# A change to a kernel

A Trainium2 kernel in raw Bass. Each change is traced through the code before it is run; then its result is given, and at the end why.

## The inputs

From the reference program:

~~~python
kernel_name = 'mk_adaln_d1_jaxref_r8_c98aa2'
~~~

The reference program's inputs, by name, type and shape:

~~~text
L0_attn_x: float32 [2, 2048, 128]
L0_attn_a_param: float32 [128]
L0_attn_w_in: float32 [8, 16, 16]
L0_attn_w_a: float32 [8, 16, 16]
L0_ffn_rw1: float32 [128, 512]
L0_ffn_rb1: float32 [512]
L0_ffn_rw2: float32 [512, 8]
L0_ffn_rb2: float32 [8]
L0_ffn_w1: float32 [8, 128, 512]
L0_ffn_b1: float32 [8, 512]
L0_ffn_w2: float32 [8, 512, 128]
L0_ffn_b2: float32 [8, 128]
L0_c: float32 [2, 128]
L0_wmod: float32 [128, 768]
~~~

## The kernel

This version passes the check below. Parts that the changes do not touch are left out, as marked.

~~~python
from contextlib import ExitStack
import concourse.bass as bass
from concourse import mybir
ALU = mybir.AluOpType
ACT = mybir.ActivationFunctionType
AX = mybir.AxisListType
F32 = mybir.dt.float32
BF16 = mybir.dt.bfloat16
F16 = mybir.dt.float16
I32 = mybir.dt.int32
U32 = mybir.dt.uint32
P = 128
EPS = 1e-5
GATE_FLOOR = 0.25
def adaln_block(nc, x, a_param, w_in, w_a, rw1, rb1, rw2, rb2, w1, b1, w2, b2, c, wmod, out):
    B, T, D = x.shape
    NH, HB, _ = w_in.shape
    HID = rw1.shape[1]
    NE = rw2.shape[1]
    TOK = B * T
    NT = TOK // P
    GT = 4
    G = GT * P
    NG = TOK // G
    GPB = NG // B
    HC = HID // P
    TOPK = 2
    HALVES = 2
    SL = HALVES * P
    REG = TOK + SL
    ROW = D + 2
    WE = HID + HC
    W2E = HC * D + 1
    U = 12
    EARLY = (GPB * G * TOPK - NE * (SL - 1)) // SL + 1
    MID = EARLY + (GPB * G * TOPK + NE * (SL - 1)) // SL - EARLY
    TILES = (TOPK * TOK + NE * (SL - 1)) // SL
    KT = TOK // SL
    LATE = TILES - EARLY
    NENT = 2 * NE
    assert D == P and HC == GT and B == 2 and NG == 8 and TILES >= 3 * U and EARLY == 9 and MID == 23
    x_t = x.rearrange("b (n p) d -> p (b n) d", p=P)
    out_t = out.rearrange("b (n p) d -> p (b n) d", p=P)
    with ExitStack() as ctx:
        def sb(name, shape, dt=F32):
            return ctx.enter_context(nc.sbuf_tensor(name, shape, dt))
# ... lines 47 to 49 left out
            return ctx.enter_context(nc.semaphore(name))
        sorted_rows = nc.dram_tensor("sorted_rows", [NE * REG + SL, ROW], F32)
        expert_out = nc.dram_tensor("expert_out", [TOPK * TOK, D], F32)
        xs = sb("xs", [P, NT, D])
        wx_bd = sb("wx_bd", [P, P])
# ... lines 55 to 60 stand in the diff
        NSB = HC + NE * HC + NE
        small = sb("small", [NSA, P])
        smallb = sb("smallb", [NSB, P])
        smallT = sb("smallT", [P, NSA])
        smallbT = sb("smallbT", [P, NSB])
        cT = smallT[:, 0:B]
        apar = smallT[:, B:B + 1]
        rb1_s = smallbT[:, 0:HC]
        b1_c = smallbT[:, HC:NSB - NE].rearrange("p (e h) -> p e h", h=HC)
        b2_c = smallbT[:, NSB - NE:NSB].unsqueeze(2)
# ... lines 71 to 75 left out
        gac = sb("gac", [P, 3, B])
        sbB = sb("sbB", [P, B, D])
        cbB = sb("cbB", [P, B, D])
        gbB = sb("gbB", [P, B, D])
        gbS = sb("gbS", [P, B, D])
# ... lines 81 to 87 stand in the diff
        ve1 = sb("ve1", [P, NT])
        rs1 = sb("rs1", [P, NT])
        st2 = sb("st2", [P, NT, 6])
        mv2 = sb("mv2", [P, NT, 2])
        ve2 = sb("ve2", [P, NT])
        rs2 = sb("rs2", [P, NT])
        shared = sb("shared", [P, U * SL])
        xn = shared[:, 0:2 * GT * D].rearrange("p (r j d) -> p r j d", r=2, d=D)
        ta = shared[:, 2 * G:4 * G].rearrange("p (r t) -> p r t", r=2)
        wmod_s = shared[:, 4 * G:4 * G + 6 * D]
        csil_b = shared[:, 4 * G + 6 * D:4 * G + 6 * D + B * P].rearrange("p (b t) -> p b t", b=B)
        yo = shared[:, :].rearrange("p (u n d) -> p u n d", u=U, d=D)
        hT = sb("hT", [P, TOK])
        tx = sb("tx", [P, TOK])
        av = sb("av", [P, TOK])
        qv = sb("qv", [P, TOK])
        yv = hT
        rows = sb("rows", [P, NT, TOPK, ROW])
        h2T = sb("h2T", [P, 2, G])
        hr = [z[:, 0:HC * G].rearrange("p (h t) -> p h t", h=HC) for z in (av, qv)]
# ... lines 108 to 114 stand in the diff
        mk = sb("mk", [P, 2, TOPK, GT, NE])
# ... lines 116 to 123 stand in the diff
        padr = sb("padr", [P, HALVES, ROW])
        kthr = sb("kthr", [1, NE, 2, KT])
        tauf = sb("tauf", [1, LATE])
        taus = sb("taus", [1, 2, LATE])
        taus2 = sb("taus2", [1, 2, LATE])
        one = sb("one", [1, NENT])
        cmpk = sb("cmpk", [1, NE, 2, KT])
# ... lines 131 to 142 left out
        pad_i = sb("pad_i", [1, NE], I32)
        xr = tx[:, 0:U * HALVES * ROW].rearrange("p (u n r) -> p u n r", u=U, n=HALVES)
        hsT = hT[:, 0:2 * HC * SL].rearrange("p (r h t) -> p r h t", r=2, h=HC)
# ... lines 146 to 149 left out
        y01 = [z[:, h * GPB * G + i * TOPK * G:h * GPB * G + (i + 1) * TOPK * G]
               .rearrange("p (k n d) -> p k n d", k=TOPK, d=D)
               for h in range(B) for z in (av, qv) for i in range(GPB // TOPK)]
        bank = [ps(f"bank{i}", [P, 512]) for i in range(8)]
        def sems(*names):
            return [sem(n) for n in names]
        s_x = sems(*(f"s_x{g}" for g in range(NG)))
        s_small, s_smallb, s_turnb, s_colsb, s_csb = sems("s_small", "s_smallb", "s_turnb", "s_colsb", "s_csb")
        s_wmod, s_wc, s_rw, s_w1, s_w2 = sems("s_wmod", "s_wc", "s_rw", "s_w1", "s_w2")
        s_zero, s_ident, s_const, s_wsel, s_wbd, s_turned, s_cols, s_absa, s_ecs, s_esp, s_cs = sems(
            "s_zero", "s_ident", "s_const", "s_wsel", "s_wbd", "s_turned", "s_cols", "s_absa", "s_ecs",
            "s_esp", "s_cs")
        s_modc, s_modb, s_modok, s_softp, s_modrow, s_dve = sems(
            "s_modc", "s_modb", "s_modok", "s_softp", "s_modrow", "s_dve")
# ... lines 164 to 172 stand in the diff
        s_xr = sems(*(f"s_xr{i}" for i in range(U)))
        s_txp, s_xT, s_w1t, s_w2t, s_l1, s_hs, s_l2, s_yT_e, s_yturn, s_yo, s_fin = sems(
            "s_txp", "s_xT", "s_w1t", "s_w2t", "s_l1", "s_hs", "s_l2", "s_yT_e", "s_yturn", "s_yo", "s_fin")
        s_out = sem("s_out")
        s_sc = sems(*(f"s_sc{i}" for i in range(U)))
        s_y01 = sems(*(f"s_y01_{g}" for g in range(NG)))
        rows_i = rows[:, :, :, :].bitcast(I32)
# ... lines 180 to 189 stand in the diff
            return slice(g * G, (g + 1) * G)
        def tiles(g):
            return slice(g * GT, (g + 1) * GT)
        PLAN = {
# ... lines 194 to 206 stand in the diff
                stats1:0 setup:0 norm1:0 setup2:0 soft:0 colsb:0 mods:0 stats1:1 csilb:0 stats1:2 norm1:1 stats1:3
                norm1:2 input:0 norm1:3 stats1:4 scan:0 norm1:4 stats1:5 input:1 resid:0 rowsA:0 input:2 norm1:5
                norm2:0 scan:1 input:3 scan:2 resid:1 scan:3 norm2:1 resid:2 consts:0 stats1:6 resid:3 norm2:2 top2:0
                norm1:6 place:0 input:4 input:5 scan:4 norm2:3 top2:1 stats1:7 place:1 resid:4 scan:5 norm1:7 top2:2
                norm2:4 resid:5 place:2 input:6 norm2:5 scan:6 top2:3 resid:6 place:3 input:7 table1:0 norm2:6 scan:7
                top2:4 resid:7 place:4 w1:0 norm2:7 w2:0 w1:1 xT:0 xT:1 top2:5 w1:2 place:5 table1b:0 rowsB:0 xT:2
                w2:1 w1:3 top2:6 xT:3 sc:0 place:6 w1:4 w2:2 xT:4 top2:7 w2:3 sc:1 place:7 xT:5 w1:5 sc:2 w2:4 w2:5
                xT:6 w1:6 sc:3 table2:0 xT:7 w1:7 w1:8 sc:4 w2:6 xT:8 sc:5 w2:7 w2:8 sc:6 w1:9 xT:9 xT:10 sc:7 w1:10
                xT:11 w1:11 w2:9 sc:8 w1:12 w2:10 w2:11 xT:12 sc:9""",
# ... lines 216 to 227 stand in the diff
                rstd2:3 send:0 send:1 rstd1:7 send:2 rstd2:4 send:3 rstd2:5 send:4 send:5 rstd2:6 send:6 send:7
                rstd2:7 send:8 send:9 send:10 send:11 send:12 send:13 send:14 send:15 scat:0 scat:1 scat:2 scat:3
                scat:4 scat:5 scat:6 scat:7 scat:8 scat:9 scat:10 scat:11 scat:12""",
        }
        PLAN = {engine: [(part.split(":")[0], int(part.split(":")[1])) for part in parts.split()]
# ... lines 233 to 236 left out
        READ = {"turn_x": s_hT, "turn_y": s_res, "turn_h": s_h2T}
        TURNS = [part for part in PLAN["tensor"] if part[0] in READ]
        DUAL = len([part for part in PLAN["tensor"][:PLAN["tensor"].index(("tx", 0))] if part[0] in READ])
# ... lines 240 to 242 left out
        def turn_bank(name, g):
            return bank[turn_slot(name, g)]
# ... lines 245 to 250 left out
        TILE_READ = {"tx": s_xT, "ty": s_yo}
        TILE_TURNS = [part for part in PLAN["tensor"] if part[0] in TILE_READ]
        def wait_tile_bank(pe, name, s):
            if not static(s) or (name, s) not in TILE_TURNS:
                if name == "tx":
# ... lines 256 to 287 left out
        def _(sp):
            sp.dma_start(xs[:, tiles(0), :], x_t[:, tiles(0), :]).then_inc(s_x[0], 16)
            sp.dma_start(wmod_s, wmod).then_inc(s_wmod, 16)
            for g in range(1, GPB):
# ... lines 292 to 298 stand in the diff
                sp.dma_start(w1_s[:, e * WE:e * WE + HID], w1[e]).then_inc(s_w1, 16)
                sp.dma_start(w2_s[:, e * W2E:e * W2E + HC * D].rearrange("p (c d) -> p c d", c=HC),
                             w2[e].rearrange("(c p) d -> p c d", p=P)).then_inc(s_w2, 16)
            def padding(row):
                sp.dma_start(sorted_rows[row, :].rearrange("(n p) r -> p n r", p=P),
                             padr[:, :, :]).then_inc(s_pad, 16)
            sp.wait_ge(s_const, 7)
            padding(slice(NE * REG, NE * REG + SL))
            def load(s, u):
                r = sp.value_load(tab[0:1, 0, bass.ds(s, 1)], min_val=0, max_val=NE * REG)
                if not (static(s) and s < U):
                    sp.wait_ge(s_sc[u], 16 * HALVES * (rounds(s, u) - 1))
                sp.dma_start(xr[:, u, :, :], sorted_rows[bass.ds(r, SL), :]
                             .rearrange("(n p) r -> p n r", p=P)).then_inc(s_xr[u], 16)
            def load_y(g):
                for k in range(TOPK):
                    sp.dma_start(y01[g][:, k, :, :],
                                 expert_out[k * TOK + g * G:k * TOK + (g + 1) * G, :]
                                 .rearrange("(n p) d -> p n d", p=P)).then_inc(s_y01[g], 16)
            sp.wait_ge(s_tab, 1)
            sp.wait_ge(s_disp[0], 16 * TOPK * GPB * GT)
            for s in range(EARLY):
                if s * HALVES * ROW + HALVES * ROW > GPB * G and s * HALVES * ROW <= GPB * G:
                    sp.wait_ge(s_y, NG)
                load(s, s % U)
            sp.wait_ge(s_pads, 1)
            for e in range(NE):
                padding(bass.ds(sp.value_load(pad_i[0:1, e:e + 1], min_val=e * REG, max_val=e * REG + TOK), SL))
            sp.wait_ge(s_tab, 2)
            sp.wait_ge(s_pad, 16 * (NE + 1))
            sp.wait_ge(s_disp[1], 16 * TOPK * GPB * GT)
            for s in range(EARLY, UNROLLED * U):
                load(s, s % U)
            def first_batch():
                landed(sp, MID - 1)
# ... lines 334 to 338 left out
            expert_steps(sp, load_and_y, TILES, first_batch)
            for g in range(TILES - LOOPS * U + 1, GPB):
                load_y(g)
            for g in range(GPB):
                sp.wait_ge(s_fin, g + 1)
                sp.dma_start(out_t[:, tiles(g), :], y01[g][:, 0, :, :]).then_inc(s_out, 16)
            landed(sp, TILES - 1)
            for g in range(GPB, NG):
                load_y(g)
        @block.gpsimd
        def _(pool):
# ... lines 350 to 355 stand in the diff
                p.affine_select(out=ident[:, :], in_=ident[:, :], compare_op=ALU.not_equal, fill=1.0,
                                base=0, pattern=[[-1, P]], channel_multiplier=1).then_inc(s_ident, 1)
            def blocks(_):
                pool.wait_ge(s_wc, 32)
                for w_c, w_bd in ((wx_c, wx_bd), (wa_c, wa_bd)):
                    blocks = w_bd[:, :].rearrange("p (h e) -> p h e", h=NH)
                    ins = p.affine_select(out=blocks, in_=w_c[:, :].unsqueeze(1).to_broadcast([P, NH, HB]),
# ... lines 363 to 369 left out
                                          pattern=[[HB, NH], [0, HB]], channel_multiplier=-1)
                ins.then_inc(s_wbd, 1)
            def rstd1(g):
                pool.wait_ge(s_var1, g + 1)
# ... lines 374 to 384 stand in the diff
                p.iota(iota_i[0:1, 256:256 + NE * 2 * KT], pattern=[[REG, NE], [SL - 1, 2], [SL, KT]], base=0,
                       channel_multiplier=0).then_inc(s_const, 1)
                for k in range(TOPK):
# ... lines 388 to 394 stand in the diff
                pool.wait_ge(s_var2, g + 1)
                p.tensor_tensor(rs2[:, tiles(g)], ve2[:, tiles(g)], half_neg[:, :], ALU.pow).then_inc(s_rstd2, 1)
            def dispatch(n):
                pool.wait_ge(s_slot, 2 * n // GT + 1)
                pool.wait_ge(s_dup, 2 * n // GT + 1)
                for t in (2 * n, 2 * n + 1):
                    for k in range(TOPK):
                        p.indirect_dma_start(
                            sorted_rows[:, :], bass.IndirectOffsetOnAxis(ap=sloti[:, k, t:t + 1], axis=0),
                            rows[:, t, k, :], None).then_inc(s_disp[t // (GPB * GT)], 16)
            last_row = pool.to_reg(TOPK * TOK - 1)
            def scatter(s):
                pool.wait_ge(s_yo, s + 1)
                for n in range(HALVES):
                    p.indirect_dma_start(
                        expert_out[:, :], bass.IndirectOffsetOnAxis(ap=xr_i[:, s % U, n, D + 1:D + 2], axis=0),
                        yo[:, s % U, n, :], None, bounds_check=last_row, oob_is_err=False).then_inc(s_sc[s % U], 16)
            run("gpsimd", {"ident": identity, "wsel": blocks, "rstd1": rstd1, "const": constants,
# ... lines 413 to 416 left out
        def _(act):
# ... lines 418 to 421 left out
            act.dma_start(smallb[0:HC, :], rb1.rearrange("(h p) -> h p", p=P)).then_inc(s_smallb, 16)
            act.dma_start(smallb[HC:NSB - NE, :], b1.rearrange("e (h p) -> (e h) p", p=P)).then_inc(s_smallb, 16)
# ... lines 424 to 430 left out
            def modulate(g):
# ... lines 432 to 434 left out
                b = g // GPB
                nc.scalar.activation(hT[:, cols(g)], turn_bank("turn_x", g)[:, :], ACT.Identity,
                                     bias=modc[:, 0, b:b + 1], scale=gac[:, 0, b:b + 1]).then_inc(s_hT, 1)
            def gates(g):
# ... lines 439 to 442 left out
                nc.scalar.activation(tx[:, cols(g)], bank[z][:, :], ACT.Tanh, scale=0.5)
                nc.scalar.activation(ta[:, g % 2, :], bank[z + 1][:, :], ACT.Tanh, scale=0.5).then_inc(s_ta, 1)
            def decay(g):
# ... lines 446 to 448 left out
                nc.scalar.activation(av[:, cols(g)], ta[:, g % 2, :], ACT.Exp, bias=softp[:, 6:7],
                                     scale=softp[:, 6:7])
                nc.scalar.activation(qv[:, cols(g)], ta[:, g % 2, :], ACT.Exp, bias=softp[:, 7:8],
                                     scale=softp[:, 7:8]).then_inc(s_exp, 1)
            def one_minus(g):
                act.wait_ge(s_exp, g + 1)
                nc.scalar.activation(qv[:, cols(g)], qv[:, cols(g)], ACT.Relu, bias=gac[:, 2, 0:1],
                                     scale=-0.25).then_inc(s_u, 1)
            def multiplier(g):
                act.wait_ge(s_u, g + 1)
                nc.scalar.activation(qv[:, cols(g)], qv[:, cols(g)], ACT.Sqrt).then_inc(s_m, 1)
            def router_copy(g):
                act.wait_ge(s_h2t, g + 1)
                if g >= 2:
                    act.wait_ge(s_rl1, HC * (g - 1))
                nc.scalar.copy(h2T[:, g % 2, :], turn_bank("turn_h", g)[:, :]).then_inc(s_h2T, 1)
            def duplicate(g):
                act.wait_ge(s_h2, g + 1)
                nc.scalar.copy(rows[:, tiles(g), 1, 0:D], rows[:, tiles(g), 0, 0:D]).then_inc(s_dup, 1)
            def router_silu(n):
                g, h = n // HC, n % HC
                if h == 0 and g == 0:
                    act.wait_ge(s_y, GPB)
                if h == 0 and g >= 2:
                    act.wait_ge(s_lg, g - 1)
# ... lines 474 to 479 stand in the diff
            def hidden(s, u):
                for q in range(2):
                    act.wait_ge(s_l1, 2 * s + q + 1)
                    if q == 0 and not (static(s) and s < 2):
                        act.wait_ge(s_l2, s - 1)
                    for h in (2 * q, 2 * q + 1):
                        ins = nc.scalar.activation(
                            hsT[:, u % 2, h, :], bank[4 + q][:, (h % 2) * SL:(h % 2 + 1) * SL],
                            ACT.Silu, bias=w1_t[:, u % 2, HID + h:HID + h + 1])
                    ins.then_inc(s_hs, 1)
            def bias_out(s, u):
                act.wait_ge(s_l2, s + 1)
                if not (static(s) and s < 2):
                    act.wait_ge(s_yturn, s - 1)
# ... lines 494 to 500 stand in the diff
                if not static(s) or s < TILES + 2:
                    bias_out(s - 2, (u - 2) % U)
                if not static(s) or s < TILES:
                    hidden(s, u)
            expert_steps(act, step, TILES + 2)
            for g in range(GPB, NG):
# ... lines 507 to 510 left out
        def _(dve):
            chain = [0]
            def link(ins):
                chain[0] += 1
                ins.then_inc(s_dve, 1)
                dve.wait_ge(s_dve, chain[0])
            v = nc.vector
            def stats(st, mv, ve, g, done):
# ... lines 519 to 524 left out
                v.tensor_scalar(ve[:, tiles(g)], mv[:, tiles(g), 1], EPS, None, ALU.add).then_inc(done, 1)
# ... lines 526 to 537 left out
            def setup(_):
                dve.wait_ge(s_turned, 1)
                v.tensor_copy(smallT[:, :], bank[7][:, 0:NSA]).then_inc(s_cols, 1)
                dve.wait_ge(s_cols, 1)
                v.scalar_tensor_tensor(softp[:, 0:1], apar, -1.0, apar, ALU.mult, ALU.max).then_inc(s_absa, 1)
            def silu_c(_):
                dve.wait_ge(s_ecs, 1)
                link(v.tensor_scalar(csil[:, 1, :], csil[:, 0, :], 1.0, None, ALU.add))
                link(v.reciprocal(csil[:, 2, :], csil[:, 1, :]))
                v.tensor_tensor(csil[:, 0, :], cT, csil[:, 2, :], ALU.mult).then_inc(s_cs, 1)
            def spread_c(_):
                dve.wait_ge(s_cs, 1)
                v.tensor_copy(csil_b[:, :, :], csil[:, 0, :].unsqueeze(2).to_broadcast([P, B, P])).then_inc(s_csb, 1)
            def columns_b(_):
                dve.wait_ge(s_turnb, 1)
                v.tensor_copy(smallbT[:, :], bank[7][:, 0:NSB]).then_inc(s_colsb, 1)
            def mod_columns(_):
                dve.wait_ge(s_modc, 1)
                link(v.tensor_copy(modc[:, :, :], bank[6][:, 0:6 * B].rearrange("p (i b) -> p i b", b=B)))
                v.memset(gac[:, 2, :], 0.25)
                v.tensor_scalar(gac[:, 0, :], modc[:, 1, :], 1.0, None, ALU.add).then_inc(s_modok, 1)
# ... lines 559 to 561 left out
                link(v.scalar_tensor_tensor(gac[:, 1, :], gac[:, 1, :], -1.0, modc[:, 2, :], ALU.add, ALU.mult))
            def softplus(_):
                dve.wait_ge(s_esp, 1)
                link(v.tensor_scalar(softp[:, 2:3], softp[:, 1:2], 2.0, None, ALU.add))
# ... lines 566 to 568 left out
                link(v.tensor_scalar(softp[:, 4:5], softp[:, 3:4], 1 / 17, 1 / 15, ALU.mult, ALU.add))
                for k in range(13, 0, -2):
                    link(v.tensor_scalar(softp[:, 4:5], softp[:, 4:5], softp[:, 3:4], 1 / k, ALU.mult, ALU.add))
                link(v.tensor_scalar(softp[:, 5:6], apar, 0.0, 0.5, ALU.max, ALU.mult))
                link(v.tensor_scalar(softp[:, 4:5], softp[:, 4:5], softp[:, 2:3], softp[:, 5:6], ALU.mult, ALU.add))
                v.tensor_scalar(softp[:, 6:7], softp[:, 4:5], -8.0, None, ALU.mult)
                v.tensor_scalar(softp[:, 7:8], softp[:, 4:5], -16.0, None, ALU.mult).then_inc(s_softp, 1)
            def gated_inputs(g):
                dve.wait_ge(s_ta, g + 1)
                v.scalar_tensor_tensor(tx[:, cols(g)], tx[:, cols(g)], 1.0, hT[:, cols(g)],
                                       ALU.add, ALU.mult).then_inc(s_in, 1)
            def scan(g):
                b = g // GPB
                dve.wait_ge(s_in, g + 1)
                dve.wait_ge(s_m, g + 1)
                link(v.scalar_tensor_tensor(tx[:, cols(g)], tx[:, cols(g)], gac[:, 1, b:b + 1], qv[:, cols(g)],
                                            ALU.mult, ALU.mult))
                if g % GPB:
                    dve.wait_ge(s_y, g)
                init = 0.0 if g % GPB == 0 else yv[:, g * G - 1:g * G]
                v.tensor_tensor_scan(yv[:, cols(g)], av[:, cols(g)], tx[:, cols(g)], init,
                                     ALU.mult, ALU.add).then_inc(s_y, 1)
            def residual(g):
                dve.wait_ge(s_yT, g + 1)
                v.tensor_tensor(xs[:, tiles(g), :], turn_bank("turn_y", g)[:, :].rearrange("p (n d) -> p n d", d=D),
                                xs[:, tiles(g), :], ALU.add).then_inc(s_res, 1)
                dve.wait_ge(s_res, g + 1)
            def ln2_norm(g):
                b = g // GPB
                dve.wait_ge(s_rstd2, g + 1)
                for j in range(GT):
                    t = g * GT + j
                    ins = v.scalar_tensor_tensor(rows[:, t, 0, 0:D], xs[:, t, :], mv2[:, t, 0:1], cbB[:, b, :],
                                                 ALU.subtract, ALU.mult)
                link(ins)
                for j in range(GT):
                    t = g * GT + j
                    ins = v.scalar_tensor_tensor(rows[:, t, 0, 0:D], rows[:, t, 0, 0:D], rs2[:, t:t + 1],
                                                 sbB[:, b, :], ALU.mult, ALU.add)
# ... lines 608 to 622 stand in the diff
                link(v.tensor_tensor(m, eid[:, :, :].unsqueeze(1).to_broadcast([P, TOPK, GT, NE]),
                                     bidf[:, :, :].unsqueeze(3).to_broadcast([P, TOPK, GT, NE]), ALU.is_equal))
                link(v.tensor_tensor(mboth[:, g, 1:, :], m[:, 0, :, :], m[:, 1, :, :], ALU.add))
                with nc.allow_low_precision(reason="whole numbers no larger than (NE - 1) * REG / P + NT"):
                    v.tensor_reduce(mboth[:, g + 1, 0, :], mboth[:, g, :, :].rearrange("p j e -> p e j"),
                                    AX.X, ALU.add).then_inc(s_mask, 1)
                dve.wait_ge(s_mask, g + 1)
            def place(g):
                dve.wait_ge(s_tdl, g + 1)
                v.tensor_scalar(rows[:, tiles(g), 0, D], tdl[:, g % 2, :], -0.5, 0.5, ALU.mult, ALU.add)
                v.tensor_scalar(rows[:, tiles(g), 1, D], tdl[:, g % 2, :], 0.5, 0.5, ALU.mult, ALU.add)
                dve.wait_ge(s_pos, g + 1)
                place_of = rank_bank(g).rearrange("p (j e) -> p j e", e=NE)
                for k in range(TOPK):
                    ins = v.tensor_tensor(picked[:, k, :, :], place_of, mk[:, g % 2, k, :, :], ALU.mult)
                link(ins)
                link(v.tensor_reduce(slotf[:, :, tiles(g)], picked[:, :, :, :], AX.X, ALU.add))
# ... lines 640 to 646 stand in the diff
                    v.tensor_scalar(cbB[:, b, :], m[:, D:2 * D], 1.0, None, ALU.add)
                    v.tensor_scalar(gbS[:, b, :], m[:, 2 * D:3 * D], 0.0, 2.0, ALU.is_ge, ALU.mult)
                    ins = v.tensor_copy(gbB[:, b, :], m[:, 2 * D:3 * D])
                ins.then_inc(s_modrow, 1)
                dve.wait_ge(s_modrow, 1)
            def gate_rows(_):
                link(v.scalar_tensor_tensor(gbB[:, :, :], gbB[:, :, :], -1.0, gbB[:, :, :], ALU.mult, ALU.max))
                link(v.tensor_scalar(gbB[:, :, :], gbB[:, :, :], GATE_FLOOR, None, ALU.max))
                link(v.scalar_tensor_tensor(gbB[:, :, :], gbS[:, :, :], -1.0, gbB[:, :, :], ALU.add, ALU.mult))
            def constants(_):
                dve.wait_ge(s_const, 5)
                dve.wait_ge(s_colsb, 1)
                v.tensor_copy(w2_s[:, :].rearrange("p (e w) -> p e w", e=NE)[:, :, HC * D:W2E], b2_c)
# ... lines 660 to 665 left out
                v.tensor_copy(kthr[:, :, :, :].rearrange("p e f k -> p (e f k)"), iota_i[0:1, 256:256 + NE * 2 * KT])
                v.memset(one[:, :], 1.0)
                v.memset(val1[:, 1, :], 1.0)
                v.memset(base[:, NENT:NENT + 1], float(4 * NE * REG))
# ... lines 670 to 675 stand in the diff
                residual(g)
# ... lines 677 to 683 stand in the diff
                link(v.tensor_tensor_scan(upto[:, 0:NE], one[:, 0:NE], full[:, :, 1], 0.0, ALU.mult, ALU.add))
                link(v.tensor_tensor(cmpt[:, 0:EARLY, 0:NE], tauf[:, 0:EARLY].unsqueeze(2).to_broadcast([1, EARLY, NE]),
                                     upto[:, 0:NE].unsqueeze(1).to_broadcast([1, EARLY, NE]), ALU.is_ge))
                link(v.tensor_tensor(cmpu[:, :, 0:EARLY, 0:NE],
                                     cmpt[:, 0:EARLY, 0:NE].unsqueeze(1).to_broadcast([1, 2, EARLY, NE]),
                                     val1[:, :, :].unsqueeze(2).to_broadcast([1, 2, EARLY, NE]), ALU.mult))
                link(v.tensor_reduce(tf[:, :, 0:EARLY], cmpu[:, :, 0:EARLY, 0:NE], AX.X, ALU.add))
                v.tensor_tensor(tab[:, :, 0:EARLY], tf[:, :, 0:EARLY], taus[:, :, 0:EARLY], ALU.add).then_inc(s_tab, 1)
                dve.wait_ge(s_tab, 1)
            def entries(_):
                link(v.scalar_tensor_tensor(taken[:, :], upto[:, 0:NE], -1.0, full[:, :, 1], ALU.mult, ALU.add))
                link(v.tensor_scalar(taken[:, :], taken[:, :], float(EARLY), 0.0, ALU.add, ALU.max))
                link(v.tensor_tensor(taken[:, :], taken[:, :], full[:, :, 1], ALU.min))
                v.tensor_tensor(nent[:, 0:NE], full[:, :, 0], taken[:, :], ALU.subtract)
                v.scalar_tensor_tensor(base[:, 0:NE], taken[:, :], float(SL), ereg[:, :], ALU.mult, ALU.add)
                link(v.scalar_tensor_tensor(base[:, NE:NENT], full[:, :, 0], float(SL), ereg[:, :], ALU.mult, ALU.add))
                v.tensor_scalar(taus2[:, 0, :], taus[:, 0, :], base[:, 0:1], None, ALU.add)
# ... lines 701 to 708 stand in the diff
                link(v.tensor_tensor_scan(upto[:, :], one[:, :], nent[:, :], 0.0, ALU.mult, ALU.add))
                v.scalar_tensor_tensor(val2[:, 0, :], nent[:, :], -float(SL), dbase[:, :], ALU.mult, ALU.add)
                link(v.tensor_tensor(cmpt[:, :, :], tauf[:, :].unsqueeze(2).to_broadcast([1, LATE, NENT]),
                                     upto[:, :].unsqueeze(1).to_broadcast([1, LATE, NENT]), ALU.is_ge))
                link(v.tensor_tensor(cmpu[:, :, :, :], cmpt[:, :, :].unsqueeze(1).to_broadcast([1, 2, LATE, NENT]),
                                     val2[:, :, :].unsqueeze(2).to_broadcast([1, 2, LATE, NENT]), ALU.mult))
                link(v.tensor_reduce(tf[:, :, :], cmpu[:, :, :, :], AX.X, ALU.add))
                link(v.tensor_tensor(tf[:, :, :], tf[:, :, :], taus2[:, :, :], ALU.add))
# ... lines 717 to 720 left out
            def take_x(s, u):
# ... lines 722 to 724 left out
                v.tensor_copy(xT[:, u % 2, :], bank[1][:, 0:SL]).then_inc(s_xT, 1)
# ... lines 726 to 739 left out
            def scale_y(s, u):
# ... lines 741 to 745 left out
                v.tensor_tensor(yo[:, u, :, :], bank[1][:, 0:SL].rearrange("p (n d) -> p n d", n=HALVES),
                                xr[:, u, :, D:D + 1].to_broadcast([P, HALVES, D]), ALU.mult).then_inc(s_yo, 1)
# ... lines 748 to 754 left out
            def combine(g):
                b = g // GPB
                dve.wait_ge(s_y01[g], 16 * TOPK)
                f0 = y01[g][:, 0, :, :]
                link(v.tensor_tensor(f0, f0, y01[g][:, 1, :, :], ALU.add))
                link(v.tensor_tensor(f0, f0, gbB[:, b, :].unsqueeze(1).to_broadcast([P, GT, D]), ALU.mult))
                v.tensor_tensor(f0, f0, xs[:, tiles(g), :], ALU.add).then_inc(s_fin, 1)
            def step(s, u):
# ... lines 763 to 768 left out
                if static(s) and s - LOOPS * U < GPB:
                    combine(s - LOOPS * U)
            expert_steps(dve, step, TILES + 2)
            for g in range(GPB, NG):
                combine(g)
        @block.tensor
        def _(pe):
            t = nc.tensor
            def transpose_group(dst, src):
                for j in range(GT):
                    ins = t.transpose(dst[:, j * P:(j + 1) * P], src(j), ident[:, :])
                return ins
            def small_turn(_):
                pe.wait_ge(s_ident, 1)
                pe.wait_ge(s_small, 32)
                t.transpose(bank[7][:, 0:NSA], small[:, :], ident[0:NSA, 0:NSA]).then_inc(s_turned, 1)
            def biases_turn(_):
                pe.wait_ge(s_cols, 1)
                pe.wait_ge(s_smallb, 48)
                t.transpose(bank[7][:, 0:NSB], smallb[:, :], ident[0:NSB, 0:NSB]).then_inc(s_turnb, 1)
            def modulation(_):
                pe.wait_ge(s_cs, 1)
                pe.wait_ge(s_wmod, 16)
                for i in range(6):
                    ins = t.matmul(bank[6][:, i * B:(i + 1) * B], wmod_s[:, i * D:(i + 1) * D], csil[:, 0, :],
                                   start=True, stop=True)
                ins.then_inc(s_modc, 1)
            def modulation_rows(_):
                pe.wait_ge(s_modok, 1)
                pe.wait_ge(s_csb, 1)
                pe.wait_ge(s_colsb, 1)
# ... lines 800 to 808 stand in the diff
                wait_turn_bank(pe, "turn_x", g)
                transpose_group(turn_bank("turn_x", g), lambda j: xn[:, g % 2, j, :]).then_inc(s_xnT, 1)
            def gate_products(g):
                if g == 0:
                    pe.wait_ge(s_wbd, 1)
                pe.wait_ge(s_hT, g + 1)
                if g >= 2:
                    pe.wait_ge(s_ta, g - 1 if g < GPB else g)
                z = gate_bank(g)
                t.matmul(bank[z][:, :], wx_bd[:, :], hT[:, cols(g)], start=True, stop=True)
                t.matmul(bank[z + 1][:, :], wa_bd[:, :], hT[:, cols(g)], start=True, stop=True).then_inc(s_z, 1)
            def y_transpose(g):
                pe.wait_ge(s_y, g + 1)
                wait_turn_bank(pe, "turn_y", g)
                transpose_group(turn_bank("turn_y", g),
                                lambda j: yv[:, g * G + j * P:g * G + (j + 1) * P]).then_inc(s_yT, 1)
            def h2_transpose(g):
                pe.wait_ge(s_h2, g + 1)
                wait_turn_bank(pe, "turn_h", g)
                transpose_group(turn_bank("turn_h", g), lambda j: rows[:, g * GT + j, 0, 0:D]).then_inc(s_h2t, 1)
            def router(n):
                g, h = n // HC, n % HC
                if n == 0:
                    pe.wait_ge(s_rw, 48)
                    pe.wait_ge(s_ta, GPB - 1)
                if h == 0:
                    pe.wait_ge(s_h2T, g + 1)
                if n >= 2:
                    pe.wait_ge(s_hr, n - 1)
                t.matmul(bank[2 + n % 2][:, :], rw1_s[:, h * P:(h + 1) * P], h2T[:, g % 2, :],
                         start=True, stop=True).then_inc(s_rl1, 1)
            def logits(g):
# ... lines 841 to 854 stand in the diff
                if g >= 1:
                    pe.wait_ge(s_slot, g)
                t.matmul(rank_bank(g), before[:, :], mboth[:, g, 1:, :].rearrange("p j e -> p (j e)"),
                         start=True, stop=False)
                for i in range(GT):
                    ins = t.matmul(rank_bank(g)[:, i * NE:GT * NE].rearrange("p (j e) -> p j e", e=NE), ones_h[:, :],
                                   mboth[:, g, i, :].unsqueeze(1).to_broadcast([P, GT - i, NE]),
                                   start=False, stop=(i == GT - 1))
# ... lines 863 to 870 stand in the diff
                for n in range(HALVES):
                    ins = t.transpose(bank[1][:, n * P:(n + 1) * P], xr[:, u, n, 0:D], ident[:, :])
                ins.then_inc(s_txp, 1)
            def layer1(s, u):
# ... lines 875 to 878 left out
                for h in range(HC):
                    if h % 2 == 0 and not (static(s) and s < 1):
                        pe.wait_ge(s_hs, 2 * (s - 1) + h // 2 + 1)
                    ins = t.matmul(bank[4 + h // 2][:, (h % 2) * SL:(h % 2 + 1) * SL],
# ... lines 883 to 885 left out
            def layer2(s, u):
# ... lines 887 to 892 left out
                for h in range(HC):
                    ins = t.matmul(bank[7][:, 0:SL], w2_t[:, u % 2, h * D:(h + 1) * D], hsT[:, u % 2, h, :],
                                   start=(h == 0), stop=(h == HC - 1))
                ins.then_inc(s_l2, 1)
            def turn_out(s, u):
                pe.wait_ge(s_yT_e, s + 1)
                wait_tile_bank(pe, "ty", s)
                for n in range(HALVES):
                    ins = t.transpose(bank[1][:, n * P:(n + 1) * P], yT[:, u % 2, n * P:(n + 1) * P], ident[:, :])
# ... lines 902 to 908 stand in the diff
                if not static(s) or s + 1 < TILES:
                    turn_rows(s + 1, (u + 1) % U)
                if not static(s) or s < TILES:
                    layer1(s, u)
# ... lines 913 to 937 left out
~~~

## The check

Each version is built for the chip and then run in the instruction-level simulator with its race detector on. The run must end, and the outputs must be finite and agree with the reference within bounds. A version can fail by a data race, a semaphore race, a deadlock, NaN or inf, wrong values, a read of memory that it has not written, or a refusal by the build. The simulator fills memory that was never written with NaN and refuses most reads of bytes that still belong to an earlier tile.

## Change 1, to the kernel above

~~~diff
--- before.py
+++ after.py
@@ -55,6 +55,10 @@
         wa_bd = sb("wa_bd", [P, P])
         rw1_s = sb("rw1_s", [P, HID])
         rw2_s = sb("rw2_s", [P, HC, NE])
+        rw2_q = sb("rw2_q", [P, HC, P // HC])
+        rb2_c = sb("rb2_c", [P, 1])
+        fold = sb("fold", [P, NE])
+        lgq = sb("lgq", [P, G])
         w1_s = sb("w1_s", [P, NE * WE])
         w2_s = sb("w2_s", [P, NE * W2E])
         NSA = B + 1
@@ -81,7 +85,6 @@
         ident = sb("ident", [P, P])
         before = sb("before", [P, P], F16)
         ones_h = sb("ones_h", [P, P], F16)
-        ones_row = sb("ones_row", [1, P])
         half_neg = sb("half_neg", [P, GT])
         st1 = sb("st1", [P, NT, 6])
         mv1 = sb("mv1", [P, NT, 2])
@@ -108,7 +111,6 @@
         iota_i = sb("iota_i", [P, 512], I32)
         eid = sb("eid", [P, GT, NE])
         ereg = sb("ereg", [1, NE])
-        lg = sb("lg", [P, GT, NE])
         best = sb("best", [P, GT, 8])
         bidx = sb("bidx", [P, GT, 8], U32)
         bidf = sb("bidf", [P, TOPK, GT])
@@ -116,8 +118,6 @@
         mboth = sb("mboth", [P, NG + 1, 1 + GT, NE], F16)
         dlt = sb("dlt", [P, 2, GT])
         tdl = sb("tdl", [P, 2, GT])
-        rb2_row = sb("rb2_row", [1, NE])
-        rb2_b = sb("rb2_b", [P, NE])
         picked = sb("picked", [P, TOPK, GT, NE])
         slotf = sb("slotf", [P, TOPK, NT])
         sloti = sb("sloti", [P, TOPK, NT], I32)
@@ -164,9 +164,9 @@
         s_var1, s_rstd1, s_xn, s_xnT, s_hT, s_z, s_ta, s_exp, s_u, s_m, s_y, s_yT = sems(
             "s_var1", "s_rstd1", "s_xn", "s_xnT", "s_hT", "s_z", "s_ta", "s_exp", "s_u", "s_m", "s_y", "s_yT")
         s_in = sem("s_in")
-        s_res, s_var2, s_rstd2, s_h2, s_h2t, s_h2T, s_dup, s_rl1, s_hr, s_lg, s_lgc, s_mask, s_pos = sems(
+        s_res, s_var2, s_rstd2, s_h2, s_h2t, s_h2T, s_dup, s_rl1, s_hr, s_lg, s_lgc, s_mask, s_pos, s_lp, s_lgq, s_quart = sems(
             "s_res", "s_var2", "s_rstd2", "s_h2", "s_h2t", "s_h2T", "s_dup", "s_rl1", "s_hr", "s_lg", "s_lgc",
-            "s_mask", "s_pos")
+            "s_mask", "s_pos", "s_lp", "s_lgq", "s_quart")
         s_dlt, s_tdl, s_slot, s_cnt, s_tab, s_pads, s_pad = sems(
             "s_dlt", "s_tdl", "s_slot", "s_cnt", "s_tab", "s_pads", "s_pad")
         s_disp = sems("s_disp0", "s_disp1")
@@ -180,10 +180,12 @@
         padr_i = padr[:, :, :].bitcast(I32)
         xr_i = xr.bitcast(I32)
         block = ctx.enter_context(nc.Block())
+        def logit_bank(g):
+            return bank[7 if g < GPB else 6][:, 0:GT * NE]
         def rank_bank(g):
-            return bank[7][:, 0:GT * NE] if g < GPB else bank[6][:, GT * NE:2 * GT * NE]
-        def counted():
-            return bank[6][:, 2 * GT * NE:2 * GT * NE + NE]
+            return bank[7 if g < GPB else 6][:, GT * NE:2 * GT * NE]
+        def counted(n):
+            return bank[7 - n][:, 2 * GT * NE:2 * GT * NE + NE]
         def gate_bank(g):
             return 2 + 2 * (g % 2) if g < GPB else 4
         def cols(g):
@@ -194,13 +196,13 @@
             "tensor": """
                 turnc:0 turnb:0 turn_x:0 mod:0 gates:0 turn_x:1 gates:1 turn_x:2 turn_x:3 gates:2 turn_y:0 modrow:0
                 gates:3 turn_x:4 turn_h:0 gates:4 turn_y:1 turn_x:5 router:0 turn_y:2 router:1 gates:5 router:2
-                turn_h:1 router:3 router:4 turn_y:3 logits:0 router:5 turn_h:2 router:6 router:7 rank:0 router:8
-                turn_x:6 router:9 logits:1 router:10 turn_h:3 router:11 turn_y:4 rank:1 gates:6 logits:2 router:12
-                turn_y:5 router:13 turn_x:7 router:14 rank:2 router:15 gates:7 turn_h:4 logits:3 router:16 turn_y:6
-                router:17 turn_h:5 router:18 rank:3 router:19 router:20 count:0 router:21 logits:4 router:22 turn_h:6
-                router:23 turn_y:7 router:24 router:25 rank:4 router:26 router:27 logits:5 tx:0 turn_h:7 tx:1 l1:0
-                router:28 tx:2 rank:5 l2:0 router:29 l1:1 logits:6 tx:3 router:30 l1:2 router:31 ty:0 rank:6 l2:1
-                logits:7 tx:4 l1:3 ty:1 l2:2 rank:7 tx:5 l1:4 ty:2 l2:3 tx:6 l1:5 ty:3 count:1 l2:4 tx:7 l1:6 ty:4
+                turn_h:1 router:3 router:4 turn_y:3 logits:0 fold:0 router:5 turn_h:2 router:6 router:7 rank:0 router:8
+                turn_x:6 router:9 logits:1 fold:1 router:10 turn_h:3 router:11 turn_y:4 rank:1 gates:6 logits:2 fold:2 router:12
+                turn_y:5 router:13 turn_x:7 router:14 rank:2 router:15 gates:7 turn_h:4 logits:3 fold:3 router:16 turn_y:6
+                router:17 turn_h:5 router:18 rank:3 router:19 router:20 count:0 router:21 logits:4 fold:4 router:22 turn_h:6
+                router:23 turn_y:7 router:24 router:25 rank:4 router:26 router:27 logits:5 fold:5 tx:0 turn_h:7 tx:1 l1:0
+                router:28 tx:2 rank:5 l2:0 router:29 l1:1 logits:6 fold:6 tx:3 router:30 l1:2 router:31 ty:0 rank:6 l2:1
+                logits:7 fold:7 tx:4 l1:3 ty:1 l2:2 rank:7 tx:5 l1:4 ty:2 l2:3 tx:6 l1:5 ty:3 count:1 l2:4 tx:7 l1:6 ty:4
                 l2:5 tx:8 l1:7 ty:5 l2:6 l1:8 ty:6 l2:7 tx:9 tx:10 l1:9 ty:7 l2:8 tx:11 l1:10 ty:8 l2:9 tx:12 l1:11
                 ty:9 l2:10""",
             "vector": """
@@ -216,12 +218,12 @@
             "scalar": """
                 ecs:0 esp:0 modulate:0 tanh:0 decay:0 modulate:1 clamp:0 mult:0 modulate:2 tanh:1 decay:1 clamp:1
                 modulate:3 tanh:2 decay:2 tanh:3 decay:3 mult:1 modulate:4 clamp:2 mult:2 clamp:3 copy:0 mult:3 tanh:4
-                decay:4 modulate:5 silu:0 silu:1 silu:2 copy:1 clamp:4 silu:3 mult:4 silu:4 dup:0 dup:1 tanh:5 silu:5
-                copy:2 silu:6 share:0 silu:7 decay:5 silu:8 modulate:6 silu:9 silu:10 dup:2 clamp:5 share:1 copy:3
-                silu:11 mult:5 tanh:6 decay:6 dup:3 silu:12 clamp:6 silu:13 modulate:7 share:2 silu:14 silu:15 mult:6
-                tanh:7 copy:4 dup:4 decay:7 silu:16 silu:17 share:3 copy:5 silu:18 clamp:7 silu:19 silu:20 mult:7
-                silu:21 copy:6 silu:22 silu:23 silu:24 share:4 silu:25 silu:26 copy:7 hid:0 dup:5 dup:6 silu:27
-                silu:28 share:5 hid:1 silu:29 dup:7 yb:0 silu:30 share:6 silu:31 yb:1 hid:2 hid:3 share:7 yb:2 hid:4
+                decay:4 modulate:5 silu:0 silu:1 silu:2 copy:1 clamp:4 silu:3 lgq:0 mult:4 silu:4 dup:0 dup:1 tanh:5 silu:5
+                copy:2 silu:6 share:0 silu:7 lgq:1 decay:5 silu:8 modulate:6 silu:9 silu:10 dup:2 clamp:5 share:1 copy:3
+                silu:11 lgq:2 mult:5 tanh:6 decay:6 dup:3 silu:12 clamp:6 silu:13 modulate:7 share:2 silu:14 silu:15 lgq:3 mult:6
+                tanh:7 copy:4 dup:4 decay:7 silu:16 silu:17 share:3 copy:5 silu:18 clamp:7 silu:19 lgq:4 silu:20 mult:7
+                silu:21 copy:6 silu:22 silu:23 silu:24 share:4 silu:25 lgq:5 silu:26 copy:7 hid:0 dup:5 dup:6 silu:27 lgq:6
+                silu:28 share:5 hid:1 silu:29 dup:7 yb:0 silu:30 share:6 silu:31 lgq:7 yb:1 hid:2 hid:3 share:7 yb:2 hid:4
                 yb:3 hid:5 yb:4 hid:6 yb:5 hid:7 yb:6 hid:8 yb:7 hid:9 yb:8 hid:10 yb:9 hid:11""",
             "gpsimd": """
                 ident:0 rstd1:0 const:0 wsel:0 rstd1:1 rstd1:2 rstd1:3 rstd1:4 rstd1:5 rstd2:0 rstd2:1 rstd2:2 rstd1:6
@@ -292,7 +294,8 @@
                 sp.dma_start(xs[:, tiles(g), :], x_t[:, tiles(g), :]).then_inc(s_x[g], 16)
             sp.dma_start(rw1_s[:, :], rw1).then_inc(s_rw, 16)
             sp.dma_start(rw2_s[:, :, :], rw2.rearrange("(c p) e -> p c e", p=P)).then_inc(s_rw, 16)
-            sp.dma_start(rb2_row[:, :], rb2.rearrange("(a e) -> a e", a=1)).then_inc(s_rw, 16)
+            sp.wait_ge(s_zero, 2)
+            sp.dma_start(rb2_c[0:NE, :], rb2.rearrange("(e a) -> e a", a=1)).then_inc(s_rw, 16)
             for g in range(GPB, NG):
                 sp.dma_start(xs[:, tiles(g), :], x_t[:, tiles(g), :]).then_inc(s_x[g], 16)
             for e in range(NE):
@@ -350,6 +353,7 @@
             p = nc.gpsimd
             def identity(_):
                 p.memset(ident[:, :], 0.0).then_inc(s_zero, 1)
+                p.memset(rb2_c[:, :], 0.0).then_inc(s_zero, 1)
                 p.memset(half_neg[:, :], -0.5).then_inc(s_const, 1)
                 pool.wait_ge(s_const, 1)
                 pool.wait_ge(s_zero, 1)
@@ -374,11 +378,11 @@
                 p.tensor_tensor(rs1[:, tiles(g)], ve1[:, tiles(g)], half_neg[:, :], ALU.pow).then_inc(s_rstd1, 1)
             def constants(_):
                 p.memset(before[:, :], 1.0).then_inc(s_zero, 1)
-                pool.wait_ge(s_zero, 2)
+                pool.wait_ge(s_zero, 3)
                 p.affine_select(out=before[:, :], in_=before[:, :], compare_op=ALU.is_gt, fill=0.0,
                                 base=0, pattern=[[1, P]], channel_multiplier=-1).then_inc(s_const, 1)
                 p.memset(ones_h[:, :], 1.0).then_inc(s_const, 1)
-                p.memset(ones_row[:, :], 1.0).then_inc(s_const, 1)
+                p.memset(rw2_q[:, :, :], 0.0).then_inc(s_const, 1)
                 p.iota(iota_i[:, 0:GT * NE], pattern=[[0, GT], [1, NE]], base=0, channel_multiplier=0)
                 p.iota(iota_i[0:1, 64:64 + LATE], pattern=[[1, LATE]], base=0, channel_multiplier=0)
                 p.iota(iota_i[0:1, 128:128 + LATE], pattern=[[SL, LATE]], base=0, channel_multiplier=0)
@@ -388,7 +392,7 @@
                     ins = p.iota(rows_i[:, :, k, D + 1], pattern=[[P, NT]], base=k * TOK, channel_multiplier=1)
                 ins.then_inc(s_const, 1)
                 p.memset(padr[:, :, :], 0.0).then_inc(s_zero, 1)
-                pool.wait_ge(s_zero, 3)
+                pool.wait_ge(s_zero, 4)
                 p.iota(padr_i[:, :, D + 1], pattern=[[P, HALVES]], base=TOPK * TOK,
                        channel_multiplier=1).then_inc(s_const, 1)
             def rstd2(g):
@@ -474,6 +478,11 @@
                 act.wait_ge(s_rl1, n + 1)
                 nc.scalar.activation(hr[g % 2][:, h, :], bank[2 + n % 2][:, :], ACT.Silu,
                                      bias=rb1_s[:, h:h + 1]).then_inc(s_hr, 1)
+            def gather_logits(g):
+                act.wait_ge(s_lp, g + 1)
+                if g >= 1:
+                    act.wait_ge(s_lg, g)
+                nc.scalar.activation(lgq[:, :], bank[6][:, :], ACT.Identity, bias=rb2_c[:, :]).then_inc(s_lgq, 1)
             def second_share(g):
                 act.wait_ge(s_dlt, g + 1)
                 nc.scalar.activation(tdl[:, g % 2, :], dlt[:, g % 2, :], ACT.Tanh, scale=0.5).then_inc(s_tdl, 1)
@@ -494,7 +503,7 @@
                 nc.scalar.activation(yT[:, u % 2, :], bank[7][:, 0:SL], ACT.Identity,
                                      bias=w2_t[:, u % 2, HC * D:W2E]).then_inc(s_yT_e, 1)
             run("scalar", {"ecs": exp_c, "esp": exp_a, "modulate": modulate, "tanh": gates, "decay": decay,
-                           "clamp": one_minus, "mult": multiplier, "copy": router_copy, "dup": duplicate, "silu": router_silu,
+                           "clamp": one_minus, "mult": multiplier, "copy": router_copy, "dup": duplicate, "silu": router_silu, "lgq": gather_logits,
                            "share": second_share, "hid": lambda s: hidden(s, s % U),
                            "yb": lambda s: bias_out(s, s % U)})
             def step(s, u):
@@ -608,15 +617,14 @@
                 ins.then_inc(s_h2, 1)
             def top2(g):
                 dve.wait_ge(s_lg, g + 1)
-                v.tensor_tensor(lg[:, :, :], bank[6][:, 0:GT * NE].rearrange("p (j e) -> p j e", e=NE),
-                                rb2_b[:, :].unsqueeze(1).to_broadcast([P, GT, NE]), ALU.add).then_inc(s_lgc, 1)
-                dve.wait_ge(s_lgc, g + 1)
+                lg = logit_bank(g).rearrange("p (j e) -> p j e", e=NE)
                 for j in range(GT):
                     ins = v.max(best[:, j, :], lg[:, j, :])
                 link(ins)
                 for j in range(GT):
                     ins = v.max_index(bidx[:, j, :], best[:, j, :], lg[:, j, :])
-                link(ins)
+                ins.then_inc(s_lgc, 1)
+                dve.wait_ge(s_lgc, g + 1)
                 v.tensor_tensor(dlt[:, g % 2, :], best[:, :, 1], best[:, :, 0], ALU.subtract).then_inc(s_dlt, 1)
                 link(v.tensor_copy(bidf[:, :, :], bidx[:, :, 0:TOPK].rearrange("p j k -> p k j")))
                 m = mk[:, g % 2, :, :, :]
@@ -640,7 +648,6 @@
                 v.tensor_copy(sloti[:, :, tiles(g)], slotf[:, :, tiles(g)]).then_inc(s_slot, 1)
             def mod_rows(_):
                 dve.wait_ge(s_modb, 1)
-                v.tensor_copy(rb2_b[:, :], bank[6][:, 3 * D:3 * D + NE])
                 for b in range(B):
                     m = bank[6 + b]
                     v.tensor_copy(sbB[:, b, :], m[:, 0:D])
@@ -670,6 +677,12 @@
                 link(v.memset(val2[:, 1, :], 1.0))
                 v.memset(val2[:, 1, NE - 1:NE], float(1 - NE))
                 v.memset(val2[:, 1, NENT - 1:NENT], 0.0)
+                dve.wait_ge(s_ident, 1)
+                dve.wait_ge(s_rw, 48)
+                link(v.tensor_tensor(fold[:, :], ident[:, 0:NE], ident[:, P // HC:P // HC + NE], ALU.add))
+                for h in range(2, HC):
+                    link(v.tensor_tensor(fold[:, :], fold[:, :], ident[:, h * (P // HC):h * (P // HC) + NE], ALU.add))
+                v.tensor_copy(rw2_q[:, :, 0:NE], rw2_s[:, :, :]).then_inc(s_quart, 1)
                 v.tensor_scalar(mboth[:, 0, 0, :], eid[:, 0, :], float(REG // P), None, ALU.mult)
                 link(v.tensor_scalar(ereg[:, :], eid[0:1, 0, :], float(REG), None, ALU.mult))
             def residual_stats(g):
@@ -677,7 +690,7 @@
                 stats(st2, mv2, ve2, g, s_var2)
             def early_table(_):
                 dve.wait_ge(s_cnt, 1)
-                link(v.tensor_tensor(cmpk[:, :, :, :], bank[7][0:1, 0:NE].unsqueeze(2).unsqueeze(3)
+                link(v.tensor_tensor(cmpk[:, :, :, :], counted(0)[0:1, :].unsqueeze(2).unsqueeze(3)
                                      .to_broadcast([1, NE, 2, KT]), kthr[:, :, :, :], ALU.is_gt))
                 link(v.tensor_reduce(full[:, :, :], cmpk[:, :, :, :], AX.X, ALU.add))
                 link(v.tensor_scalar(val1[:, 0, :], full[:, :, 1], -float(SL), float(REG), ALU.mult, ALU.add))
@@ -701,8 +714,8 @@
                 link(v.tensor_tensor(dbase[:, :], base[:, 1:NENT + 1], base[:, 0:NENT], ALU.subtract))
             def late_table(_):
                 dve.wait_ge(s_cnt, 2)
-                v.tensor_copy(pad_i[:, :], counted()[0:1, :]).then_inc(s_pads, 1)
-                link(v.tensor_tensor(cmpk[:, :, 0, :], counted()[0:1, :].unsqueeze(2).to_broadcast([1, NE, KT]),
+                v.tensor_copy(pad_i[:, :], counted(1)[0:1, :]).then_inc(s_pads, 1)
+                link(v.tensor_tensor(cmpk[:, :, 0, :], counted(1)[0:1, :].unsqueeze(2).to_broadcast([1, NE, KT]),
                                      kthr[:, :, 0, :], ALU.is_gt))
                 link(v.tensor_reduce(nent[:, NE:NENT], cmpk[:, :, 0, :], AX.X, ALU.add))
                 link(v.tensor_tensor(nent[:, NE:NENT], nent[:, NE:NENT], full[:, :, 0], ALU.subtract))
@@ -800,9 +813,6 @@
                 for b in range(B):
                     ins = t.matmul(bank[6 + b][:, 0:3 * D], csil_b[:, b, :], wmod_s[:, 3 * D:6 * D],
                                    start=True, stop=True)
-                pe.wait_ge(s_rw, 48)
-                pe.wait_ge(s_const, 5)
-                ins = t.matmul(bank[6][:, 3 * D:3 * D + NE], ones_row[:, :], rb2_row[:, :], start=True, stop=True)
                 ins.then_inc(s_modb, 1)
             def xn_transpose(g):
                 pe.wait_ge(s_xn, g + 1)
@@ -841,14 +851,22 @@
                 pe.wait_ge(s_hr, HC * (g + 1))
                 if g == 0:
                     pe.wait_ge(s_modrow, 1)
+                    pe.wait_ge(s_quart, 1)
                 else:
-                    pe.wait_ge(s_lgc, g)
-                if g > GPB:
+                    pe.wait_ge(s_lgq, g)
+                    if g > GPB:
+                        pe.wait_ge(s_slot, g)
+                for h in range(HC):
+                    part = slice(h * (P // HC), (h + 1) * (P // HC))
+                    ins = t.matmul(bank[6][part, :], rw2_q[:, h, :], hr[g % 2][:, h, :], start=True, stop=True)
+                ins.then_inc(s_lp, 1)
+            def fold_logits(g):
+                pe.wait_ge(s_lgq, g + 1)
+                if g >= 1:
                     pe.wait_ge(s_slot, g)
                 for j in range(GT):
-                    for h in range(HC):
-                        ins = t.matmul(bank[6][:, j * NE:(j + 1) * NE], hr[g % 2][:, h, j * P:(j + 1) * P],
-                                       rw2_s[:, h, :], start=(h == 0), stop=(h == HC - 1))
+                    ins = t.matmul(logit_bank(g)[:, j * NE:(j + 1) * NE], lgq[:, j * P:(j + 1) * P], fold[:, :],
+                                   start=True, stop=True)
                 ins.then_inc(s_lg, 1)
             def ranks(g):
                 pe.wait_ge(s_mask, g + 1)
@@ -863,8 +881,7 @@
                 ins.then_inc(s_pos, 1)
             def count(n):
                 pe.wait_ge(s_slot, (n + 1) * GPB)
-                to = bank[7][:, 0:NE] if n == 0 else counted()
-                t.matmul(to, ones_h[:, :], mboth[:, (n + 1) * GPB, 0, :], start=True, stop=True).then_inc(s_cnt, 1)
+                t.matmul(counted(n), ones_h[:, :], mboth[:, (n + 1) * GPB, 0, :], start=True, stop=True).then_inc(s_cnt, 1)
             def turn_rows(s, u):
                 pe.wait_ge(s_xr[u], 16 * rounds(s, u))
                 wait_tile_bank(pe, "tx", s)
@@ -902,7 +919,7 @@
                 ins.then_inc(s_yturn, 1)
             run("tensor", {"turnc": small_turn, "turnb": biases_turn, "mod": modulation, "modrow": modulation_rows,
                            "turn_x": xn_transpose, "gates": gate_products, "turn_y": y_transpose,
-                           "turn_h": h2_transpose, "router": router, "logits": logits, "rank": ranks, "count": count,
+                           "turn_h": h2_transpose, "router": router, "logits": logits, "fold": fold_logits, "rank": ranks, "count": count,
                            "tx": lambda s: turn_rows(s, s % U), "l1": lambda s: layer1(s, s % U),
                            "l2": lambda s: layer2(s, s % U), "ty": lambda s: turn_out(s, s % U)})
             def step(s, u):
~~~

### Trace

1. Hunks in order.
   - Buffers: adds rw2_q [128,4,32], rb2_c [128,1], fold [128,NE] and lgq [128,512]. Drops ones_row, lg, rb2_row and rb2_b.
   - Semaphores: adds s_lp, s_lgq and s_quart.
   - Banks: logit_bank is columns 0:32 and rank_bank columns 32:64, both of bank 7 (g<4) or bank 6. counted(n) is columns 64:72 of bank 7-n.
   - PLAN: tensor gains fold:g after each logits:g. scalar gains lgq:0..7.
   - sync: waits s_zero 2, then loads rb2_c. gpsimd: adds memsets, and its s_zero thresholds rise by one.
   - ACT: gather_logits. DVE: top2 reads PSUM directly, and consts builds fold and rw2_q.
   - PE: modrow loses the rb2 product, logits is rewritten, fold_logits is new, and count is re-targeted.

2. Sizes. EARLY == 9 needs (4096 - 255·NE)//256 = 8, so NE = 8. Then GPB = 4, GT·NE = 32 and P//HC = 32. Growth is 512 + 4 + 32 + 2048 added against 512 + 128 + 32 + 32 removed, about 1.9 KB per partition. The total cannot be formed because allocations are left out.

3. Are the gpsimd thresholds still right? s_zero gets ident 1, rb2_c 2, before 3, padr 4; the waits are 1, 3 and 4. s_const keeps its count, since the rw2_q memset replaces ones_row as increment 4. The sync wait `sp.wait_ge(s_zero, 2)` puts the rb2_c load after its memset. ident:0 is the first gpsimd part and waits on nothing from sync, so no cycle forms there.

4. Who writes rw2_q, fold and rb2_c before the first read? DVE consts waits s_const 5 (the memset was increment 4), s_ident 1 and s_rw 48. It links the fold additions, then `v.tensor_copy(rw2_q[:, :, 0:NE], rw2_s[:, :, :]).then_inc(s_quart, 1)`. PE logits:0 has `pe.wait_ge(s_quart, 1)`. ACT reads rb2_c only after s_lp, which follows s_rw 48. The three s_rw loads still total 48.

5. Is the arithmetic right? `bank[6][part, :]` for h = 0..3 has outputs [32,512] at partitions 0, 32, 64 and 96, one full bank wide. Each product uses start=True in its own quadrant, and the Trainium skill's PSUM page makes the clear bank × quadrants written, so none disturbs another. lgq adds rb2 on partitions 0..7 only, the remaining bias being zero. fold has ones at rows e, 32+e, 64+e and 96+e, so the product sums the four partials and counts the bias once. The values agree with the old form.

6. Bank sharing. For g<4, fold(g) writes bank 7 after `pe.wait_ge(s_slot, g)`, when place(g-1) has finished reading. rank(g) waits s_mask g+1, after both scans of the logits. For g≥4, fold(g) waits s_lgq g+1 before overwriting bank 6, and logits(g) for g>4 waits s_slot g. count:0 waits s_slot 4, and early_table reads counted(0) after s_cnt 1. The rank accumulation sits in one uninterrupted PE block, so a fold start=True never cuts it. hr reuse by silu at g≥2 waits s_lg g-1, now raised by fold(g-2), later than the logits reads.

7. Do the new waits fit the engines' orders? First trips:
   - logits:0 needs s_hr 4 (silu:3), s_modrow and s_quart. lgq:0 follows silu:3 on ACT, and consts:0 precedes top2:0 on DVE.
   - fold:1 needs s_slot 1. place:0 needs rank:0 (earlier on PE) and share:0 (before silu:7 and lgq:1 on ACT). This closes.
   - fold:2 needs place:1, thus share:1, which precedes lgq:2. fold:3 needs place:2, thus share:2, which precedes lgq:3.

8. Middle trips. logits:4 has no s_slot wait (4 > 4 is false) and needs s_hr 20; silu:19 precedes lgq:4. fold:4 needs place:3, and share:3 precedes lgq:4. logits:5 waits s_slot 5, so place:4, which needs s_tdl 5 from share:4. ACT reads `silu:24 share:4 silu:25 lgq:5`, so share:4 is issued first. These also complete.

9. Trip g = 6: is share:5 ahead of lgq:6? The ACT list reads `copy:7 hid:0 dup:5 dup:6 silu:27 lgq:6`, and the next row is `silu:28 share:5 hid:1`. share:5 is behind lgq:6.
   - lgq:6: `act.wait_ge(s_lp, g + 1)`, that is s_lp 7, raised only by logits:6.
   - logits:6: g > GPB, so `pe.wait_ge(s_slot, g)`, that is s_slot 6, raised one per place, so by place:5.
   - place:5: `dve.wait_ge(s_tdl, g + 1)`, that is s_tdl 6, raised one per share, so by share:5.
   - share:5 comes after lgq:6 in ACT's one instruction stream.

10. Could another increment break this ring? s_tdl is raised only in second_share, s_slot only at the end of place, and s_lp only in logits. With shares 0..4 done s_tdl stands at 5, s_slot at 5 and s_lp at 6. The body of run is left out, but each PLAN string becomes an ordered list and one engine's waits block what follows on it. Before the change logits:6 had the same s_slot 6 wait, yet ACT had nothing between silu:27 and share:5 that depended on logits:6; silu:28 needs only router:28, ahead of it on PE. The inserted lgq:6 closes the cycle.

11. Last trip: lgq:7 stands after share:6 in `silu:30 share:6 silu:31 lgq:7`, so logits:7's s_slot 7 could be met there; only g = 6 is misplaced.

12. Operand legality. top2 takes PSUM logits as one input beside SBUF best, which is a single PSUM tensor input. The partition starts of the quadrant outputs are multiples of 32. ACT reading bank 6 with a [128,1] bias is an ordinary form. Nothing here gives the build an operand fault.

13. Weighing. The data path, banks and counts hold. The ring ACT lgq:6 → PE logits:6 → DVE place:5 → ACT share:5 does not depend on timing, so the run is expected to stop there with the engines waiting on each other, before any output is complete.

Verdict before the run: it deadlocks (chance of passing: 3 in 100).

### Result

The version deadlocked.

~~~text
DeadlockException: Deadlock detected!
simulate(): machine quiescent with 33 timeline(s) still parked — deadlock:
  core 0 I-1380: parked on SemWait { wait: SyncWait { sync_type: semaphore, id: 161, ant_name: Some("s_lp"), wait_mode: sem_ge_imm, wait_value: Some(7), wait_reg: None }, receive_overhead_ns: 4 }
  core 0 I-214: parked on SemWait { wait: SyncWait { sync_type: semaphore, id: 169, ant_name: Some("s_pads"), wait_mode: sem_ge_imm, wait_value: Some(1), wait_reg: None }, receive_overhead_ns: 0 }
  core 0 I-2534: parked on SemWait { wait: SyncWait { sync_type: semaphore, id: 165, ant_name: Some("s_tdl"), wait_mode: sem_ge_imm, wait_value: Some(6), wait_reg: None }, receive_overhead_ns: 7 }
[cut]
~~~

## Trying a fix

Step 9 found this ring. The printed lines match it: I-1380 is parked at s_lp 7, the wait of `lgq:6`, and I-2534 at s_tdl 6, the wait of `place:5`. The list is cut; `share:5` must precede `lgq:6`.

~~~diff
--- before.py
+++ after.py
@@ -223,6 +223,6 @@
                 silu:11 lgq:2 mult:5 tanh:6 decay:6 dup:3 silu:12 clamp:6 silu:13 modulate:7 share:2 silu:14 silu:15 lgq:3 mult:6
                 tanh:7 copy:4 dup:4 decay:7 silu:16 silu:17 share:3 copy:5 silu:18 clamp:7 silu:19 lgq:4 silu:20 mult:7
-                silu:21 copy:6 silu:22 silu:23 silu:24 share:4 silu:25 lgq:5 silu:26 copy:7 hid:0 dup:5 dup:6 silu:27 lgq:6
-                silu:28 share:5 hid:1 silu:29 dup:7 yb:0 silu:30 share:6 silu:31 lgq:7 yb:1 hid:2 hid:3 share:7 yb:2 hid:4
+                silu:21 copy:6 silu:22 silu:23 silu:24 share:4 silu:25 lgq:5 silu:26 copy:7 hid:0 dup:5 dup:6 silu:27
+                silu:28 share:5 lgq:6 hid:1 silu:29 dup:7 yb:0 silu:30 share:6 silu:31 lgq:7 yb:1 hid:2 hid:3 share:7 yb:2 hid:4
                 yb:3 hid:5 yb:4 hid:6 yb:5 hid:7 yb:6 hid:8 yb:7 hid:9 yb:8 hid:10 yb:9 hid:11""",
             "gpsimd": """
~~~

`silu:28` needs `router:28` and `fold:5`, and `share:5` needs `top2:5`; none needs `logits:6`, so `place:5` can finish. `hid:1` and `silu:29` now wait behind `lgq:6`, but the tensor parts ahead of `logits:6` need no `hid` or `silu` part later than `hid:0` and `silu:27`. Trip 7 has `share:6` ahead of `lgq:7`. No count or buffer changes. What remains is a race or wrong values that the deadlock hid, and waits in left-out lines. Chance of passing: 86 in 100.

The patched version passed the check.

The run confirms that the new order ends without the deadlock, and that no race or wrong value shows in the simulator; the patched version was not run on a chip. The patch cures the ring: one part moves, no wait is dropped and change 1 stays whole. The try's "now" is wrong: `hid:1` and `silu:29` stood behind `lgq:6` in change 1 too, so the patch gives up no order for them. Putting `share:5` directly ahead of `lgq:6`, before `silu:28`, would break the same ring.

## Why change 1 failed

The rule is the code's: a part waits behind every earlier wait in its engine's list. Before change 1, no scalar part ahead of `share:5` waited for `logits:6`, so the wait of `logits:6` on `place:5` could always be met. A chip would likely hang too: the Trainium skill's page "Debugging Trainium Hangs" lists an unsatisfiable set of semaphore waits as a cause.

The trace in hindsight. The verdict was right, by the true cause, and step 9 decided it. The passing run bears it out, since moving `lgq:6` alone removed the deadlock.

Step 10 has one false clause, "silu:28 needs only router:28". `silu:28` is g = 7, h = 0, so it also runs `act.wait_ge(s_lg, g - 1)`, value 6. That was raised by `logits:5` before the change and is raised by `fold:5` after it, both ahead of `logits:6` on the tensor engine, so the ring stands. Step 1 says that the gpsimd `s_zero` thresholds rise by one; the first stays at 1 and only the other two rise, as step 3 has it.

The list order in step 10 rests on the left-out body of `run`; the deadlock and its cure by a reordering support it. The patched version keeps the bank sharing, memsets and quadrant products of steps 3 to 6, and passed the simulator.

To carry over. When a part with a wait is inserted into an in-order engine list, follow its wait back through the other engines for every index, and check that no link needs a part placed later in that same list; here seven of the eight `lgq` placements were sound.
